# A change to a kernel

A Trainium2 kernel in raw Bass. Each change is traced through the code before it is run; then its result is given, and at the end why.

## The inputs

From the reference program:

~~~python
kernel_name = 'mk_seq_postln_d2_jaxref_r8_6aff57'
~~~

The reference program's inputs, by name, type and shape:

~~~text
L0_attn_x: float32 [2, 512, 512]
L0_attn_codes_attn: int32 [4, 512, 512]
L0_attn_scales_attn: float32 [4, 512, 8]
L0_attn_codes_gu: int32 [2, 1792, 512]
L0_attn_scales_gu: float32 [2, 1792, 8]
L0_attn_codes_down: int32 [512, 1792]
L0_attn_scales_down: float32 [512, 28]
L0_attn_lora_A_h: float32 [6, 16, 512]
L0_attn_lora_A_down: float32 [16, 1792]
L0_attn_lora_B_attn: float32 [4, 512, 16]
L0_attn_lora_B_gu: float32 [2, 1792, 16]
L0_attn_lora_B_down: float32 [512, 16]
L0_ffn_codes: int32 [512, 512]
L0_ffn_absmax: float32 [512, 8]
L0_ffn_lora_A: float32 [64, 512]
L0_ffn_lora_B: float32 [512, 64]
L1_attn_Wqkv: float32 [512, 384]
L1_attn_bqkv: float32 [384]
L1_attn_Wo: float32 [128, 512]
L1_attn_bo: float32 [512]
L1_ffn_A: float32 [64, 16, 512]
L1_ffn_B: float32 [64, 512, 16]
L1_ffn_Wr: float32 [64, 512]
~~~

## The kernel

This version passes the check below. Parts that the changes do not touch are left out, as marked.

~~~python
from contextlib import ExitStack
import concourse.bass as bass
from concourse import mybir
P = 128
H = 512
KT = H // P
TOK = 1024
TT = TOK // P
SEQ = 512
NB = TOK // SEQ
TPB = SEQ // P
FF = 1792
NF = FF // P
QB = 64
RANK = 16
FFN_RANK = 64
HD = 128
EXPERTS, TOPK, ERANK = 64, 16, 16
ER = EXPERTS * ERANK
# ... lines 20 to 34 left out
       0.7229568362236023, 1.0]
def line(sign, a, b):
    slope = sign * (NF4[b] - NF4[a]) / (b - a)
# ... lines 38 to 44 stand in the diff
    chunks += [("g", 0), ("u", 0), ("g", 1), ("u", 1), ("d", 0)]
# ... lines 46 to 52 stand in the diff
SPLIT = [c for c in CHUNKS if c[0] not in "qk"]
SCALED = [c for c in CHUNKS if c[0] not in "qkv"]
RING_CODES = 3
RING_W = 3
RING_PLANE = 3
RING_H = 5
RING_GU = 2
RING_LN = 4
def vector_order():
    order = []
    def lut(c):
        j = CHUNKS.index(c)
        order.append(("lut", c))
        if j and CHUNKS[j - 1] in SPLIT:
# ... lines 67 to 112 stand in the diff
    gi = len(GROUPS) - 1
    for r in range(TT + 6):
        if r < TT:
            order += [("down", gi, t) for t in range(2 * r, min(2 * r + 2, TT))]
            order.append(("stat", 0, r))
# ... lines 118 to 124 left out
        if 0 <= r - 4 < TT:
            order.append(("norm", 1, r - 4))
        if 0 <= r - 5 < TT:
            order.append(("turn", 1, r - 5))
    for b in range(NB):
        order += [("qkv", b), ("vturn", b)]
# ... lines 131 to 147 stand in the diff
    with ExitStack() as ctx:
        bn6 = ctx.enter_context(nc.sbuf_tensor("bn6", [P, RING_LN, 6], F32))
        mv = ctx.enter_context(nc.sbuf_tensor("mv", [P, RING_LN, 2], F32))
# ... lines 151 to 156 stand in the diff
        def sem(name):
            return ctx.enter_context(nc.semaphore(name))
        code = at("code", 0, [P, RING_CODES, 512], I32)
        scale = at("scale", 6, [P, RING_CODES, 512])
# ... lines 161 to 163 left out
        act_f = at("act_f", 30, [P, 2, 512])
        xs = at("xs", 34, [P, KT, TOK])
        x_hi = at("x_hi", 50, [P, KT, TOK], F32R)
        x_lo = at("x_lo", 66, [P, KT, TOK], F32R)
        m1_hi = at("m1_hi", 82, [P, KT, H], F32R)
        m1_lo = at("m1_lo", 90, [P, KT, H], F32R)
        h_hi = at("h_hi", 50, [P, RING_H, TOK], F32R)
        h_lo = at("h_lo", 70, [P, RING_H, TOK], F32R)
# ... lines 172 to 181 stand in the diff
        p4 = at("p4", 141, [P, TOK], F32R)
        a4_hi = at("a4_hi", 205, [P, KT, P], F32R)
        x1_hi = at("x1_hi", 146, [P, KT, TOK], F32R)
        x1_lo = at("x1_lo", 162, [P, KT, TOK], F32R)
        gu_hi = at("gu_hi", 178, [P, RING_GU, 2, KT, P], F32R)
        gu_lo = at("gu_lo", 186, [P, RING_GU, 2, KT, P], F32R)
# ... lines 188 to 190 left out
        lb_qkv = at("lb_qkv", 192, [3 * RANK, 512])
        bu4 = at("bu4", 194, [P, FF], F32R)
        la_d = at("la_d", 201, [P, 512])
# ... lines 194 to 209 stand in the diff
        eb_lo = at("eb_lo", 130, [P, ER // P, H], F32R)
        wqkv_raw = at("wqkv_raw", 194, [P, KT, 3 * HD])
        wout_raw = at("wout_raw", 200, [P, H])
        br_qkv = at("br_qkv", 202, [P, 3])
        wqkv_hi = at("wqkv_hi", 82, [P, KT, 3 * HD], F32R)
        wqkv_lo = at("wqkv_lo", 88, [P, KT, 3 * HD], F32R)
        wout_hi = at("wout_hi", 94, [P, H], F32R)
        wout_lo = at("wout_lo", 96, [P, H], F32R)
# ... lines 218 to 221 left out
        k_hi = at("k_hi", 4, [P, SEQ], F32R)
        k_lo = at("k_lo", 6, [P, SEQ], F32R)
        vT = at("vT", 8, [P, SEQ])
        v_hi = at("v_hi", 10, [P, TPB, HD], F32R)
        v_lo = at("v_lo", 12, [P, TPB, HD], F32R)
# ... lines 227 to 234 stand in the diff
        left1 = at("left1", 24, [P, 2, EXPERTS])
        left2 = at("left2", 24.5, [P, 2, EXPERTS])
        gexp = at("gexp", 25, [P, 2, EXPERTS])
        gate = at("gate", 25.5, [P, 2, EXPERTS])
        sc_qkv = at("sc_qkv", 205, [P, 12, H // QB])
# ... lines 240 to 246 left out
        ginv = at("ginv", 26.75, [P, 2])
        bank = [ctx.enter_context(nc.psum_tensor(f"bank{i}", [P, 512], F32)) for i in range(8)]
# ... lines 249 to 254 stand in the diff
        s_ps = bank[6:8]
        oT_ps = bank[3]
        score_ps = bank[2:4]
        hid_ps = bank[6:8]
# ... lines 259 to 261 left out
        x_in = sem("x_in")
        eye_in = sem("eye_in")
        lora_in = sem("lora_in")
        lorad_in = sem("lorad_in")
        loraf_in = sem("loraf_in")
        bgu_in = sem("bgu_in")
        a4_in = sem("a4_in")
# ... lines 269 to 272 left out
        weight_ready = sem("weight_ready")
        lora_ready = sem("lora_ready")
        lora_added = sem("lora_added")
        eye_mid = sem("eye_mid")
        hi_done = sem("hi_done")
        lo_done = sem("lo_done")
        xhi_done = sem("xhi_done")
        xlo_done = sem("xlo_done")
        m1_ready = sem("m1_ready")
        m1_third = sem("m1_third")
        m1_f = sem("m1_f")
        m1hi_done = sem("m1hi_done")
        m1lo_done = sem("m1lo_done")
        x1_ready = sem("x1_ready")
# ... lines 287 to 290 left out
        bprep_done = sem("bprep_done")
# ... lines 292 to 294 left out
        gate_ready = sem("gate_ready")
        unit_ready = sem("unit_ready")
        silu_done = sem("silu_done")
        h_done = sem("h_done")
        hhi_done = sem("hhi_done")
        hlo_done = sem("hlo_done")
# ... lines 301 to 306 stand in the diff
        norm_done = sem("norm_done")
        turn_ready = sem("turn_ready")
# ... lines 309 to 311 left out
        attn_in = sem("attn_in")
        bo_in = sem("bo_in")
        ea_in = sem("ea_in")
        eb_in = sem("eb_in")
        whi_done = sem("whi_done")
        wlo_done = sem("wlo_done")
# ... lines 318 to 341 left out
        V, T = vector_order(), tensor_order()
        TAIL = tail_order()
        def split_no(c):
            return SPLIT.index(c) + 1
# ... lines 346 to 352 stand in the diff
        n = 0
        for x in TAIL:
            if x[0] in ("turn", "vturn", "pturn", "hturn"):
                turn_no[x] = n
                n += 2 if x[0] == "hturn" else 1
# ... lines 358 to 367 left out
        def dest(c):
# ... lines 369 to 376 left out
            if kind == "d":
                return wd_hi[:, k % RING_H, :], wd_lo[:, k % RING_H, :]
            return wff_hi[:, k, :], wff_lo[:, k, :]
        def shaped(c, w):
            return w.rearrange("p (k o) -> p k o", k=KT) if c[0] in "gu" else w
# ... lines 382 to 404 stand in the diff
                if c in SCALED:
                    i = SCALED.index(c)
                    if i >= RING_CODES:
                        before = CHUNKS.index(SCALED[i - RING_CODES])
                        sp.wait_ge(weight_ready, before + 1)
                    src = scales[i].unsqueeze(1).to_broadcast([2, QB, 512])
                    for g in range(2):
# ... lines 412 to 431 stand in the diff
                sp.dma_start(out[t * P:(t + 1) * P, :], rows[:, t, :]).then_inc(out_done, 16)
            sp.wait_ge(out_done, 16 * TT)
        @block.gpsimd
        def _(pool):
            pool.memset(neg_half[:, :], -0.5).then_inc(neg_half_set, 1)
            mults = 0
            for item in V:
                kind = item[0]
                if kind == "lut":
                    c = item[1]
                    j = CHUNKS.index(c)
                    w = wf[:, j % RING_W, :]
                    pool.wait_ge(lut_step, 6 * (j + 1))
                    if j >= RING_W:
                        before = [x for x in CHUNKS[:j - RING_W + 1] if x in SPLIT]
                        if before:
                            pool.wait_ge(lo_done, split_no(before[-1]))
                        pool.wait_ge(weight_ready, j)
                    pool.tensor_tensor(w, halves[:, j % 2, 0, :], halves[:, j % 2, 1, :],
                                       ALU.subtract).then_inc(diff_done, 1)
                    pool.wait_ge(diff_done, j + 1)
                    done = mult_done if c[0] in "kv" else weight_ready
                    mults += c[0] in "kv"
                    if c in SCALED:
                        i = SCALED.index(c)
                        pool.wait_ge(scale_in[i % RING_CODES], 32 * (i // RING_CODES + 1))
                        pool.tensor_tensor(w, w, scale[:, i % RING_CODES, :], ALU.mult).then_inc(done, 1)
                    else:
# ... lines 460 to 462 left out
                        pool.tensor_tensor(wv, wv, sv.to_broadcast([P, H // QB, QB]), ALU.mult)\
                            .then_inc(done, 1)
                    if c[0] in "kv":
                        pool.wait_ge(mult_done, mults)
                        pool.wait_ge(weight_ready, j)
                        pool.tensor_tensor(w, w, wf[:, (j - 1) % RING_W, :], ALU.add)\
                            .then_inc(weight_ready, 1)
                elif kind == "split":
                    c = item[1]
                    hi, lo = dest(c)
# ... lines 473 to 484 stand in the diff
                    pool.wait_ge(neg_half_set, 1)
                    pool.wait_ge(var_ready, i + 1)
# ... lines 487 to 499 left out
        def _(act):
            act.dma_start(sc_qkv[:, :, :], scales_qkv).then_inc(sqkv_in, 16)
            act.dma_start(ident[:, :], eye).then_inc(eye_in, 16)
            act.dma_start(la_o[:, :], loA_o).then_inc(lora_in, 16)
# ... lines 504 to 514 stand in the diff
                kind = item[0]
                if kind == "lut":
                    c = item[1]
                    j = CHUNKS.index(c)
# ... lines 519 to 523 left out
                    for i, (slope, start, func) in enumerate(steps):
# ... lines 525 to 527 left out
                        nc.scalar.activation(plane[m % RING_PLANE][:, :], src, func, bias=float(start),
                                             scale=float(slope)).then_inc(plane_ready, 1)
                elif kind == "split":
                    c = item[1]
                    j = CHUNKS.index(c)
                    hi, _ = dest(c)
                    act.wait_ge(weight_ready, j + 1)
                    if c in MERGED:
                        act.wait_ge(lora_added, MERGED.index(c) + 1)
                    if c[0] in "gu" and c[1] == 1:
                        act.wait_ge(lora_ready, 2 * KT)
                    if c[0] in "gu" and c[1] >= RING_GU:
                        act.wait_ge(unit_ready, 2 * (c[1] - RING_GU) + 2)
                    if c[0] == "d" and c[1] == 0:
                        act.wait_ge(m1_ready, KT)
                    if c[0] == "d" and c[1] == RING_H - 1:
                        act.wait_ge(p_ready, NB)
# ... lines 545 to 559 stand in the diff
                    act.wait_ge(x1_ready, n + 1)
                    copy(x1_hi[:, o, b * SEQ:(b + 1) * SEQ], mm_ps[n % 4][:, :], x1hi_done)
# ... lines 562 to 568 stand in the diff
                elif kind == "p":
# ... lines 570 to 596 stand in the diff
                    L, t = item[1:]
                    i = turn_no[item]
                    hi = xa_hi if L == 0 else xb_hi
                    act.wait_ge(turn_ready, i + 1)
                    if L == 0:
                        act.wait_ge(lo_done, len(SPLIT))
                    if L == 1:
                        act.wait_ge(down_ready, TT * len(GROUPS))
                    if L == 2:
# ... lines 606 to 612 stand in the diff
                    act.wait_ge(ffn_ready, TT)
                    if b:
                        act.wait_ge(s_ready, TPB * b)
# ... lines 616 to 643 left out
                elif kind == "ot":
                    b = item[1]
                    act.wait_ge(oT_ready, b + 1)
                    if b:
                        act.wait_ge(wo_ready, TPB * b)
# ... lines 649 to 656 left out
                elif kind == "hturn":
                    t, i = item[1], turn_no[item]
                    for c in range(2):
                        act.wait_ge(turn_ready, i + c + 1)
                        if t >= 2 and c == 0:
# ... lines 662 to 667 stand in the diff
                last = None
                for i, (ah, al, bh, bl) in enumerate(terms):
                    for n, (a, b) in enumerate(((ah, bh), (ah, bl), (al, bh))):
                        last = nc.tensor.matmul(ps, a, b, start=start and i == 0 and n == 0,
                                                stop=stop and i == len(terms) - 1 and n == 2)
                return last
            def lora(c):
                i = MERGED.index(c)
                if i:
                    pe.wait_ge(lora_added, i)
                kind, k = c
                if kind == "o":
                    a, b = la_o[:, k * P:(k + 1) * P], lb_o[:, :]
                elif kind == "v":
                    a, b = lb_qkv[:, k * P:(k + 1) * P], la_qkv[:, :]
                elif kind == "d":
                    pe.wait_ge(lorad_in, 32)
                    r = slice(32 * (k // 4), 32 * (k // 4) + RANK)
                    a, b = la_d[r, (k % 4) * P:(k % 4 + 1) * P], lb_d[r, :]
                else:
                    pe.wait_ge(loraf_in, 32)
# ... lines 689 to 702 stand in the diff
            pe.wait_ge(xlo_done, 2 * KT)
            for n in range(NB * KT):
                b, o = n // KT, n % KT
                if n >= 4:
                    pe.wait_ge(x1hi_done, n - 3)
                    pe.wait_ge(xs_done, n - 3)
# ... lines 709 to 715 stand in the diff
                pe.wait_ge(xs_done, NB * KT)
# ... lines 717 to 750 stand in the diff
                pe.wait_ge(lo_done, split_no(("d", last_f)))
                tk = slice(t * P, (t + 1) * P)
                ps = down_bank(gi, t)
                last = product(ps[:, :], [(h_hi[:, f % RING_H, tk], h_lo[:, f % RING_H, tk],
                                           wd_hi[:, f % RING_H, :], wd_lo[:, f % RING_H, :])
                                          for f in GROUPS[gi]], stop=gi > 0)
                if gi == 0:
                    pe.wait_ge(eye_in, 16)
                    for k in range(KT):
                        last = nc.tensor.matmul(ps[:, k * P:(k + 1) * P], xs[:, k, tk], ident[:, :],
                                                start=False, stop=k == KT - 1)
                last.then_inc(down_ready, 1)
# ... lines 763 to 774 stand in the diff
                return last
            def turn_free(i):
# ... lines 777 to 780 left out
            def rows_wait(i):
                if i < 2:
                    pe.wait_ge(h_done, 2 * NF)
                    pe.wait_ge(down_added, TT * (len(GROUPS) - 1))
# ... lines 785 to 787 left out
            for item in TAIL:
# ... lines 789 to 791 left out
                elif kind == "turn":
# ... lines 793 to 796 left out
                    turn(turn_ps[i % 2], rows[:, t, :]).then_inc(turn_ready, 1)
                elif kind == "ffn":
                    t = item[1]
                    rows_wait(rows_no[item])
                    pe.wait_ge(turnlo_done, turn_no[("turn", 0, t)] + 1)
                    pe.wait_ge(turnhi_done, turn_no[("turn", 0, t)] + 1)
                    pe.wait_ge(hi_done, len(SPLIT))
                    pe.wait_ge(lo_done, len(SPLIT))
                    tk = slice(t * P, (t + 1) * P)
                    product(rows_ps[rows_no[item] % 2][:, :],
                            [(xa_hi[:, k, tk], xa_lo[:, k, tk], wff_hi[:, k, :], wff_lo[:, k, :])
                             for k in range(KT)]).then_inc(ffn_ready, 1)
# ... lines 809 to 815 stand in the diff
                        pe.wait_ge(exp_done, TPB * b)
                        pe.wait_ge(qkvhi_done, 3 * b)
                    tk = slice(b * SEQ, (b + 1) * SEQ)
                    for m in range(3):
                        cut = slice(m * HD, (m + 1) * HD)
# ... lines 821 to 823 left out
                elif kind == "vturn":
# ... lines 825 to 827 left out
                    turn(turn_ps[i % 2], vT).then_inc(turn_ready, 1)
# ... lines 829 to 863 left out
                elif kind == "score":
# ... lines 865 to 868 left out
                    pe.wait_ge(attn_in, 64)
                    if t < 2:
                        pe.wait_ge(oTlo_done, NB)
                        pe.wait_ge(qkvhi_done, 3 * NB)
                    else:
                        pe.wait_ge(gate_done, t - 1)
                    tk = slice(t * P, (t + 1) * P)
                    for n, (part, k) in enumerate((part, k) for part in (xb_hi, xb_lo) for k in range(KT)):
                        last = nc.tensor.matmul(score_ps[t % 2][:, 0:EXPERTS], part[:, k, tk].bitcast(F32),
                                                wr[:, k, :], start=n == 0, stop=n == 2 * KT - 1)
                    last.then_inc(score_ready, 1)
                elif kind == "h":
# ... lines 881 to 886 stand in the diff
                        cut = slice(c * 512, (c + 1) * 512)
                        product(hid_ps[c][:, :], [(xb_hi[:, k, tk], xb_lo[:, k, tk], ea_hi[:, k, cut], ea_lo[:, k, cut])
                                                  for k in range(KT)]).then_inc(hid_ready, 1)
                elif kind == "hturn":
                    t, i = item[1], turn_no[item]
                    for c in range(2):
                        turn_free(i + c)
                        pe.wait_ge(hg_done, 2 * t + c + 1)
                        turn(turn_ps[(i + c) % 2], hg[:, t % 2, c * 512:(c + 1) * 512]).then_inc(turn_ready, 1)
                elif kind == "mix":
# ... lines 897 to 901 left out
                    pe.wait_ge(wlo_done, len(late_weights()))
                    product(rows_ps[rows_no[item] % 2][:, :],
                            [(hgT_hi[:, t % 2, m, :], hgT_lo[:, t % 2, m, :], eb_hi[:, m, :], eb_lo[:, m, :])
                             for m in range(ER // P)]).then_inc(mix_ready, 1)
# ... lines 906 to 912 stand in the diff
                kind = item[0]
                if kind == "lut":
                    c = item[1]
                    j = CHUNKS.index(c)
                    src = code[:, j % RING_CODES, :]
                    dve.wait_ge(codes_in[j % RING_CODES], 16 * (j // RING_CODES + 1))
                    for i in range(6):
                        m, side = 6 * j + i, i % 2
                        lines = (UPPER, LOWER)[side]
                        ps, acc = plane[m % RING_PLANE][:, :], half[:, side, :]
# ... lines 923 to 934 left out
                elif kind == "split" and item[1] in MERGED:
# ... lines 936 to 939 left out
                    dve.wait_ge(lora_ready, i + 1)
                    if c[0] != "f":
                        nc.vector.tensor_tensor(w, lora_ps[:, :], w, ALU.add).then_inc(lora_added, 1)
                    else:
# ... lines 944 to 948 left out
                        nc.vector.tensor_tensor(d, d, ident[:, :], ALU.add).then_inc(lora_added, 1)
                elif kind == "xsplit":
                    k, b = item[1] // NB, item[1] % NB
                    tk = slice(b * SEQ, (b + 1) * SEQ)
                    dve.wait_ge(xhi_done, item[1] + 1)
# ... lines 954 to 970 stand in the diff
                    tk = slice(b * SEQ, (b + 1) * SEQ)
                    dve.wait_ge(x1hi_done, n + 1)
                    dve.wait_ge(xlo_done, 2 * KT)
                    low(x1_lo[:, o, tk], mm_ps[n % 4][:, :], x1_hi[:, o, tk], x1lo_done)
                    nc.vector.tensor_tensor(xs[:, o, tk], mm_ps[n % 4][:, :], xs[:, o, tk], ALU.add)\
# ... lines 976 to 1006 stand in the diff
                        nc.vector.tensor_tensor(rows[:, t, :], down_bank(gi, t)[:, :], rows[:, t, :], ALU.add)\
                            .then_inc(down_added, 1)
            for item in TAIL:
                kind = item[0]
                if kind == "down":
                    gi, t = item[1:]
                    n = gi * TT + t
                    dve.wait_ge(down_ready, n + 1)
                    dve.wait_ge(down_added, (gi - 1) * TT + t + 1)
                    nc.vector.tensor_tensor(rows[:, t, :], down_bank(gi, t)[:, :], rows[:, t, :], ALU.add)\
                        .then_inc(down_added, 1)
# ... lines 1018 to 1031 left out
                        nc.vector.scalar_tensor_tensor(src, rows_ps[rows_no[("mix", t)] % 2][:, :], EXPERT_SCALE,
                                                       src, ALU.mult, ALU.add).then_inc(res_done, 1)
# ... lines 1034 to 1158 left out
    for kind, k in CHUNKS:
        cut, blk = slice(k * P, (k + 1) * P), slice(2 * k, 2 * k + 2)
# ... lines 1161 to 1163 left out
        elif kind in "qkv":
            codes.append(ca["qkv".index(kind)][cut])
        elif kind in "gu":
# ... lines 1167 to 1181 left out
    la_d = np.zeros((P, 512), np.float32)
    lb_d = np.zeros((P, 512), np.float32)
# ... lines 1184 to 1196 left out
        loA_gu=tiles(A4.T), loB_gu=np.stack(B4, 1), loA_d=la_d, loB_d=lb_d,
        loA_f=np.asarray(a["L0_ffn_lora_A"]), loB_f=np.asarray(a["L0_ffn_lora_B"]).T,
# ... lines 1199 to 1201 left out
        ex_A=tiles(eA.reshape(ER, H).T),
# ... lines 1203 to 1217 left out
~~~

## The check

Each version is built for the chip and then run in the instruction-level simulator with its race detector on. The run must end, and the outputs must be finite and agree with the reference within bounds. A version can fail by a data race, a semaphore race, a deadlock, NaN or inf, wrong values, a read of memory that it has not written, or a refusal by the build. The simulator fills memory that was never written with NaN and refuses most reads of bytes that still belong to an earlier tile.

## Change 1, to the kernel above

~~~diff
--- before.py
+++ after.py
@@ -38,7 +38,8 @@
     return slope, sign * NF4[a] - slope * a
 UPPER = [line(1, 8, 9), line(1, 10, 11), line(1, 12, 13), line(1, 14, 15)]
 LOWER = [line(-1, 6, 5), line(-1, 4, 3), line(-1, 2, 1), (1.5 * (NF4[0] - NF4[1]), -NF4[0])]
-GROUPS = [range(0, 4), range(4, 8), range(8, 11), range(11, 14)]
+GROUPS = [range(f, f + 2) for f in range(0, NF, 2)]
+FFN_AT = {5 + 2 * k: k for k in range(KT)}
 def chunk_list():
     chunks = [("o", k) for k in range(KT)]
     chunks += [(m, k) for k in range(KT) for m in ("q", "k", "v")]
@@ -46,7 +47,8 @@
     for f in range(1, NF):
         chunks += [("g", f + 1), ("u", f + 1)] if f + 1 < NF else []
         chunks += [("d", f)]
-    return chunks + [("f", k) for k in range(KT)]
+        chunks += [("f", FFN_AT[f])] if f in FFN_AT else []
+    return chunks
 CHUNKS = chunk_list()
 NJ = len(CHUNKS)
 MERGED = [c for c in CHUNKS if c[0] in "ovdf"]
@@ -67,46 +69,52 @@
             order.append(("split", CHUNKS[j - 1]))
     for j in range(16):
         lut(CHUNKS[j])
+    order.extend(("xsplit", i) for i in range(KT))
     lut(("g", 0))
-    order.extend(("m1", i) for i in range(2))
-    order.extend(("xsplit", i) for i in range(2 * KT))
-    order.extend(("m1", i) for i in range(2, KT))
+    order.extend(("m1", i) for i in range(KT))
+    order.extend(("xsplit", i) for i in range(KT, 2 * KT))
     lut(("u", 0))
-    order.extend(("x1", n) for n in range(2))
+    order.extend(("x1", n) for n in range(3))
+    order.append(("bprep", 0))
     lut(("g", 1))
-    order.extend(("x1", n) for n in range(2, 4))
+    order.extend(("x1", n) for n in range(3, 6))
     lut(("u", 1))
-    order.append(("bprep", 0))
-    order.extend(("x1", n) for n in range(4, 8))
+    order.extend(("x1", n) for n in range(6, 8))
     order.extend(("p", b) for b in range(NB))
     for f in range(NF):
-        luts = [("g", f + 1), ("u", f + 1)] if 1 <= f < NF - 1 else []
-        due = [gi for gi in range(len(GROUPS) - 1) if GROUPS[gi][-1] + 1 == f - 1]
-        downs = [("down", due[0], t) for t in range(TT)] if due else []
-        for c in luts:
-            order.extend(downs[:3])
-            del downs[:3]
-            lut(c)
-        order.extend(downs)
-        if f < NF - 1:
-            order.append(("unit", 2 * f))
-            lut(("d", f))
-        else:
-            lut(("d", f))
-            order.append(("unit", 2 * f))
-        order.append(("unit", 2 * f + 1))
-    for k in range(KT):
-        lut(("f", k))
+        downs = downs_beside(f)
+        ahead = [("g", f + 1), ("u", f + 1)] if 1 <= f < NF - 1 else [None, None]
+        for b, c in enumerate(ahead):
+            if c:
+                lut(c)
+            elif f == NF - 1 and b == 0:
+                lut(("d", f))
+            order.append(("silu", 2 * f + b))
+            order.extend(downs[2 * b:2 * b + 1])
+            if b and f < NF - 1:
+                lut(("d", f))
+            if b and f in FFN_AT:
+                lut(("f", FFN_AT[f]))
+            order.append(("h", 2 * f + b))
+            order.extend(downs[2 * b + 1:2 * b + 2])
     order.append(("split", CHUNKS[-1]))
     return order
+def downs_beside(f):
+    g = f // 2 - 1
+    return [("down", g, t) for t in range(4 * (f % 2), 4 * (f % 2) + 4)] if g >= 0 else []
 def tensor_order():
     order = []
     for f in range(NF):
-        order.append(("lora", ("d", f)))
-        order += [("unit", 2 * f), ("unit", 2 * f + 1)]
-        for gi in range(len(GROUPS) - 1):
-            if GROUPS[gi][-1] + 1 == f:
-                order += [("down", gi, t) for t in range(TT)]
+        downs = downs_beside(f)
+        for b in range(NB):
+            order.append(("gate", 2 * f + b))
+            order.extend(downs[2 * b:2 * b + 1])
+            order.append(("up", 2 * f + b))
+            order.extend(downs[2 * b + 1:2 * b + 2])
+            if b == 0:
+                order.append(("lora", ("d", f)))
+            elif f in FFN_AT:
+                order.append(("lora", ("f", FFN_AT[f])))
     return order
 def tail_order():
     order = []
@@ -131,17 +139,21 @@
         order += [("s", b, 0), ("s", b, 1), ("pturn", b, 0), ("s", b, 2), ("pturn", b, 1), ("s", b, 3),
                   ("pturn", b, 2), ("pturn", b, 3), ("ot", b)]
         order += [("wo", TPB * b + i) for i in range(TPB)]
-    for r in range(TT + 5):
+    for r in range(TT + 6):
         if r < TT:
             order.append(("stat", 2, r))
         if 0 <= r - 1 < TT:
             order.append(("norm", 2, r - 1))
         if 0 <= r - 2 < TT:
-            order += [("turn", 2, r - 2), ("score", r - 2), ("h", r - 2)]
+            order.append(("turn", 2, r - 2))
+        if 0 <= r - 4 < TT:
+            order.append(("hturn", r - 4))
         if 0 <= r - 3 < TT:
-            order += [("hturn", r - 3), ("mix", r - 3), ("stat", 3, r - 3)]
+            order += [("score", r - 3), ("h", r - 3)]
         if 0 <= r - 4 < TT:
-            order.append(("norm", 3, r - 4))
+            order += [("mix", r - 4), ("stat", 3, r - 4)]
+        if 0 <= r - 5 < TT:
+            order.append(("norm", 3, r - 5))
     return order
 def build(nc, codes, scales, scales_qkv, eye, xT, loA_o, loB_o, loA_qkv, loB_qkv, loA_gu, loB_gu,
           loA_d, loB_d, loA_f, loB_f, w_qkv, b_qkv, w_o, b_o, ex_A, ex_B, w_r, out):
@@ -151,6 +163,7 @@
         veps = ctx.enter_context(nc.sbuf_tensor("veps", [P, RING_LN], F32))
         rstd = ctx.enter_context(nc.sbuf_tensor("rstd", [P, RING_LN], F32))
         neg_half = ctx.enter_context(nc.sbuf_tensor("neg_half", [P, 1], F32))
+        low_rows = ctx.enter_context(nc.sbuf_tensor("low_rows", [P, 1], F32))
         base = (nc.sbuf_base + 63) // 64 * 64
         def at(name, kb, shape, dt=F32):
             return nc.alloc_sbuf_tensor_at(name, shape, dt, offset=base + int(kb * 1024))
@@ -172,10 +185,10 @@
         rows = at("rows", 98, [P, TT, H])
         bgu_raw = at("bgu_raw", 98, [P, 2, FF])
         a4_raw = at("a4_raw", 112, [P, KT, P])
-        wq_hi = at("wq_hi", 114, [P, KT, H], F32R)
-        wq_lo = at("wq_lo", 122, [P, KT, H], F32R)
-        wo_hi = at("wo_hi", 130, [P, KT, H], F32R)
-        wo_lo = at("wo_lo", 138, [P, KT, H], F32R)
+        wq_hi = at("wq_hi", 146, [P, KT, H], F32R)
+        wq_lo = at("wq_lo", 154, [P, KT, H], F32R)
+        wo_hi = at("wo_hi", 162, [P, KT, H], F32R)
+        wo_lo = at("wo_lo", 170, [P, KT, H], F32R)
         wd_hi = at("wd_hi", 114, [P, RING_H, H], F32R)
         wd_lo = at("wd_lo", 124, [P, RING_H, H], F32R)
         bg4 = at("bg4", 134, [P, FF], F32R)
@@ -194,16 +207,16 @@
         lb_d = at("lb_d", 203, [P, 512])
         a4_lo = at("a4_lo", 132, [P, KT, P], F32R)
         ident = at("ident", 207, [P, P])
-        la_f = at("la_f", 141, [FFN_RANK, 512])
-        lb_f = at("lb_f", 143, [FFN_RANK, 512])
-        wff_hi = at("wff_hi", 146, [P, KT, H], F32R)
-        wff_lo = at("wff_lo", 154, [P, KT, H], F32R)
+        la_f = at("la_f", 90, [FFN_RANK, 512])
+        lb_f = at("lb_f", 92, [FFN_RANK, 512])
+        wff_hi = at("wff_hi", 34, [P, KT, H], F32R)
+        wff_lo = at("wff_lo", 42, [P, KT, H], F32R)
         xa_hi = at("xa_hi", 0, [P, KT, TOK], F32R)
         xa_lo = at("xa_lo", 16, [P, KT, TOK], F32R)
         xb_hi = at("xb_hi", 50, [P, KT, TOK], F32R)
         xb_lo = at("xb_lo", 66, [P, KT, TOK], F32R)
-        ea_raw = at("ea_raw", 34, [P, KT, ER])
-        eb_raw = at("eb_raw", 34, [P, ER // P, H])
+        ea_raw = at("ea_raw", 146, [P, KT, ER])
+        eb_raw = at("eb_raw", 146, [P, ER // P, H])
         ea_hi = at("ea_hi", 162, [P, KT, ER], F32R)
         ea_lo = at("ea_lo", 178, [P, KT, ER], F32R)
         eb_hi = at("eb_hi", 114, [P, ER // P, H], F32R)
@@ -227,8 +240,8 @@
         oT_hi = at("oT_hi", 14, [P, SEQ], F32R)
         oT_lo = at("oT_lo", 16, [P, SEQ], F32R)
         prob = at("prob", 18, [P, 2, SEQ])
-        pT_hi = at("pT_hi", 146, [P, TPB, SEQ], F32R)
-        pT_lo = at("pT_lo", 154, [P, TPB, SEQ], F32R)
+        pT_hi = at("pT_hi", 34, [P, TPB, SEQ], F32R)
+        pT_lo = at("pT_lo", 42, [P, TPB, SEQ], F32R)
         hg = at("hg", 0, [P, 2, ER])
         hgT_hi = at("hgT_hi", 8, [P, 2, ER // P, P], F32R)
         hgT_lo = at("hgT_lo", 16, [P, 2, ER // P, P], F32R)
@@ -249,6 +262,7 @@
         plane = bank[0:RING_PLANE]
         lora_ps = bank[3]
         mm_ps = bank[4:8]
+        unit_ps = bank[4:7]
         turn_ps = bank[0:2]
         rows_ps = bank[4:6]
         qkv_ps = [bank[6], bank[7], bank[2]]
@@ -301,6 +315,7 @@
         down_ready = sem("down_ready")
         down_added = sem("down_added")
         neg_half_set = sem("neg_half_set")
+        low_rows_set = sem("low_rows_set")
         bn_step = sem("bn_step")
         var_ready = sem("var_ready")
         rstd_ready = sem("rstd_ready")
@@ -346,7 +361,7 @@
         def group_of(f):
             return next(i for i, g in enumerate(GROUPS) if f in g)
         def down_bank(gi, t):
-            return mm_ps[t % 4] if gi < len(GROUPS) - 1 else mm_ps[2 + t % 2]
+            return bank[7] if gi < len(GROUPS) - 1 else bank[7 - t % 2]
         def slot_free_down(f):
             return TT * (group_of(f - RING_H) + 1)
         turn_no = {}
@@ -382,23 +397,36 @@
         def late_weights():
             pieces = []
             for k in range(KT):
+                pieces.append((wqkv_raw[:, k, :], wqkv_hi[:, k, :], wqkv_lo[:, k, :], attn_in, 64))
+            pieces.append((wout_raw[:, :], wout_hi[:, :], wout_lo[:, :], attn_in, 64))
+            for k in range(KT):
                 for h in range(ER // 512):
                     cut = slice(h * 512, (h + 1) * 512)
                     pieces.append((ea_raw[:, k, cut], ea_hi[:, k, cut], ea_lo[:, k, cut], ea_in, 16))
-            for k in range(KT):
-                pieces.append((wqkv_raw[:, k, :], wqkv_hi[:, k, :], wqkv_lo[:, k, :], attn_in, 64))
-            pieces.append((wout_raw[:, :], wout_hi[:, :], wout_lo[:, :], attn_in, 64))
             for m in range(ER // P):
                 pieces.append((eb_raw[:, m, :], eb_hi[:, m, :], eb_lo[:, m, :], eb_in, 16))
             return pieces
         N_EA, N_ATTN = KT * (ER // 512), KT + 1
-        late_at = {None: range(N_EA), ("turn", 0, 3): range(N_EA, N_EA + N_ATTN),
-                   ("turn", 1, 2): range(N_EA + N_ATTN, len(late_weights()))}
+        late_at = {x: n for n, x in enumerate([("turn", 0, t) for t in range(3, TT)]
+                                              + [("turn", 1, t) for t in range(TT)]
+                                              + [("s", b, q) for b in range(NB) for q in range(TPB)])}
         block = ctx.enter_context(nc.Block())
         @block.sync
         def _(sp):
             for j, c in enumerate(CHUNKS):
                 s = j % RING_CODES
+                if c == ("o", 3):
+                    sp.dma_start(xs[:, :, :], xT).then_inc(x_in, 16)
+                if c == ("k", 1):
+                    sp.dma_start(bgu_raw[:, :, :], loB_gu).then_inc(bgu_in, 16)
+                    sp.dma_start(a4_raw[:, :, :], loA_gu).then_inc(a4_in, 16)
+                if c == ("k", 2):
+                    sp.dma_start(la_d[:, :], loA_d).then_inc(lorad_in, 16)
+                    sp.dma_start(lb_d[:, :], loB_d).then_inc(lorad_in, 16)
+                if c == ("g", 3):
+                    sp.wait_ge(x1_ready, NB * KT)
+                    sp.dma_start(la_f[:, :], loA_f).then_inc(loraf_in, 16)
+                    sp.dma_start(lb_f[:, :], loB_f).then_inc(loraf_in, 16)
                 if j >= RING_CODES:
                     sp.wait_ge(lut_step, 6 * (j - RING_CODES + 1))
                 sp.dma_start(code[:, s, :], codes[j]).then_inc(codes_in[s], 16)
@@ -412,20 +440,17 @@
                         sp.dma_start(scale[g * QB:(g + 1) * QB, i % RING_CODES, :],
                                      src[g]).then_inc(scale_in[i % RING_CODES], 16)
             sp.wait_ge(unit_ready, 2 * NF)
-            sp.dma_start(la_f[:, :], loA_f).then_inc(loraf_in, 16)
-            sp.dma_start(lb_f[:, :], loB_f).then_inc(loraf_in, 16)
-            sp.wait_ge(down_ready, TT)
-            sp.dma_start(ea_raw[:, :, :], ex_A).then_inc(ea_in, 16)
-            sp.wait_ge(lora_ready, MERGED.index(("d", NF - 1)) + 1)
+            sp.wait_ge(lora_ready, len(MERGED))
             sp.dma_start(wqkv_raw[:, :, :], w_qkv).then_inc(attn_in, 16)
             sp.dma_start(wout_raw[:, :], w_o).then_inc(attn_in, 16)
             sp.dma_start(br_qkv[:, :], b_qkv).then_inc(attn_in, 16)
             sp.dma_start(wr[:, :, :], w_r).then_inc(attn_in, 16)
+            sp.dma_start(ea_raw[:, :, :], ex_A).then_inc(ea_in, 16)
             sp.wait_ge(hhi_done, 2 * NF)
             sp.wait_ge(hlo_done, 2 * NF)
             sp.dma_start(bo_rows[:, :], b_o.to_broadcast([P, H])).then_inc(bo_in, 16)
-            sp.wait_ge(whi_done, N_EA)
-            sp.wait_ge(wlo_done, N_EA)
+            sp.wait_ge(whi_done, N_ATTN + N_EA)
+            sp.wait_ge(wlo_done, N_ATTN + N_EA)
             sp.dma_start(eb_raw[:, :, :], ex_B).then_inc(eb_in, 16)
             for t in range(TT):
                 sp.wait_ge(norm_done, norm_no[(3, t)] + 1)
@@ -473,12 +498,18 @@
                     pool.wait_ge(hi_done, split_no(c))
                     w = wf[:, CHUNKS.index(c) % RING_W, :]
                     pool.tensor_tensor(lo, shaped(c, w), hi.bitcast(F32), ALU.subtract).then_inc(lo_done, 1)
+                elif kind == "h":
+                    n = item[1]
+                    f, b = n // NB, n % NB
+                    hs = slice(b * SEQ, (b + 1) * SEQ)
+                    pool.wait_ge(hhi_done, n + 1)
+                    pool.tensor_tensor(h_lo[:, f % RING_H, hs], act_f[:, n % 2, :],
+                                       h_hi[:, f % RING_H, hs].bitcast(F32), ALU.subtract).then_inc(hlo_done, 1)
             def late(item):
-                for n in late_at.get(item, ()):
-                    raw, hi, lo, _, _ = late_weights()[n]
-                    pool.wait_ge(whi_done, n + 1)
+                if item in late_at:
+                    raw, hi, lo, _, _ = late_weights()[late_at[item]]
+                    pool.wait_ge(whi_done, late_at[item] + 1)
                     pool.tensor_tensor(lo, raw, hi.bitcast(F32), ALU.subtract).then_inc(wlo_done, 1)
-            late(None)
             for item in TAIL:
                 if item[0] == "stat":
                     i = stat_no[item[1:]]
@@ -504,11 +535,6 @@
             act.dma_start(lb_o[:, :], loB_o).then_inc(lora_in, 16)
             act.dma_start(la_qkv[:, :], loA_qkv).then_inc(lora_in, 16)
             act.dma_start(lb_qkv[:, :], loB_qkv).then_inc(lora_in, 16)
-            act.dma_start(xs[:, :, :], xT).then_inc(x_in, 16)
-            act.dma_start(la_d[:, :], loA_d).then_inc(lorad_in, 16)
-            act.dma_start(lb_d[:, :], loB_d).then_inc(lorad_in, 16)
-            act.dma_start(bgu_raw[:, :, :], loB_gu).then_inc(bgu_in, 16)
-            act.dma_start(a4_raw[:, :, :], loA_gu).then_inc(a4_in, 16)
             def copy(dst, src, done):
                 nc.scalar.activation(dst, src, ACT.Copy).then_inc(done, 1)
             for item in V:
@@ -545,15 +571,16 @@
                     if c[0] == "d" and c[1] >= RING_H:
                         act.wait_ge(down_ready, slot_free_down(c[1]))
                     if c[0] == "f":
-                        act.wait_ge(unit_ready, 2 * NF)
+                        act.wait_ge(down_ready, TT)
                     copy(hi, shaped(c, wf[:, j % RING_W, :]), hi_done)
                 elif kind == "xsplit":
                     k, b = item[1] // NB, item[1] % NB
                     act.wait_ge(x_in, 16)
                     copy(x_hi[:, k, b * SEQ:(b + 1) * SEQ], xs[:, k, b * SEQ:(b + 1) * SEQ], xhi_done)
                 elif kind == "m1":
-                    act.wait_ge(m1_f, item[1] + 1)
-                    copy(m1_hi[:, item[1], :], act_f[:, item[1] % 2, :], m1hi_done)
+                    act.wait_ge(m1_ready, KT)
+                    nc.scalar.activation(m1_hi[:, item[1], :], mm_ps[item[1]][:, :], ACT.Copy, scale=1.0 / 3.0)\
+                        .then_inc(m1hi_done, 1)
                 elif kind == "x1":
                     n = item[1]
                     b, o = n // KT, n % KT
@@ -562,7 +589,7 @@
                 elif kind == "bprep":
                     act.wait_ge(bgu_in, 16)
                     act.wait_ge(a4_in, 16)
-                    act.wait_ge(m1_ready, KT)
+                    act.wait_ge(weight_ready, 16)
                     copy(bg4[:, :], bgu_raw[:, 0, :], bprep_hi)
                     copy(bu4[:, :], bgu_raw[:, 1, :], bprep_hi)
                     copy(a4_hi[:, :, :], a4_raw[:, :, :], bprep_hi)
@@ -570,27 +597,27 @@
                     b = item[1]
                     act.wait_ge(p_ready, b + 1)
                     copy(p4[:, b * SEQ:(b + 1) * SEQ], mm_ps[b][:, :], phi_done)
-                elif kind == "unit":
+                elif kind == "silu":
                     n = item[1]
-                    f, b = n // NB, n % NB
                     act.wait_ge(gate_ready, n + 1)
                     if n >= 2:
                         act.wait_ge(hlo_done, n - 1)
-                    nc.scalar.activation(act_f[:, n % 2, :], mm_ps[2 * (n % 2)][:, :], ACT.Silu)\
+                    nc.scalar.activation(act_f[:, n % 2, :], unit_ps[2 * n % 3][:, :], ACT.Silu)\
                         .then_inc(silu_done, 1)
+                elif kind == "h":
+                    n = item[1]
+                    f, b = n // NB, n % NB
                     act.wait_ge(h_done, n + 1)
                     if f >= RING_H:
                         act.wait_ge(down_ready, slot_free_down(f))
                     copy(h_hi[:, f % RING_H, b * SEQ:(b + 1) * SEQ], act_f[:, n % 2, :], hhi_done)
             def late(item):
-                for n in late_at.get(item, ()):
-                    raw, hi, lo, arrived, count = late_weights()[n]
+                if item in late_at:
+                    raw, hi, lo, arrived, count = late_weights()[late_at[item]]
                     act.wait_ge(arrived, count)
                     act.wait_ge(unit_ready, 2 * NF)
-                    if item:
-                        act.wait_ge(down_ready, TT * len(GROUPS))
+                    act.wait_ge(down_ready, TT * len(GROUPS))
                     copy(hi, raw, whi_done)
-            late(None)
             for item in TAIL:
                 kind = item[0]
                 if kind == "turn":
@@ -606,7 +633,6 @@
                         act.wait_ge(qkv_ready, 3 * NB)
                     copy(hi[:, :, t * P:(t + 1) * P],
                          turn_ps[i % 2][:, :].rearrange("p (k c) -> p k c", k=KT), turnhi_done)
-                    late(item)
                 elif kind == "qkv":
                     b = item[1]
                     act.wait_ge(attn_in, 64)
@@ -662,6 +688,7 @@
                             act.wait_ge(mix_ready, t - 1)
                         copy(hgT_hi[:, t % 2, c * 4:(c + 1) * 4, :],
                              turn_ps[(i + c) % 2][:, :].rearrange("p (k c) -> p k c", k=4), turnhi_done)
+                late(item)
         @block.tensor
         def _(pe):
             def product(ps, terms, start=True, stop=True):
@@ -689,14 +716,24 @@
                     a, b = la_f[:, k * P:(k + 1) * P], lb_f[:, :]
                 nc.tensor.matmul(lora_ps[:, :], a, b, start=True, stop=True).then_inc(lora_ready, 1)
             pe.wait_ge(lora_in, 64)
-            for c in MERGED[:2 * KT]:
+            for c in MERGED[:KT + 1]:
                 lora(c)
-            pe.wait_ge(hi_done, split_no(("v", KT - 1)))
-            pe.wait_ge(lo_done, split_no(("v", KT - 1)))
-            for i in range(KT):
-                cut = slice(i * P, (i + 1) * P)
-                product(mm_ps[i][:, :], [(wq_hi[:, k, cut], wq_lo[:, k, cut], wo_hi[:, k, :], wo_lo[:, k, :])
-                                         for k in range(KT)]).then_inc(m1_ready, 1)
+            pe.wait_ge(eye_in, 16)
+            for k in range(KT):
+                pe.wait_ge(hi_done, split_no(("v", k)))
+                pe.wait_ge(lo_done, split_no(("v", k)))
+                for i in range(KT):
+                    cut = slice(i * P, (i + 1) * P)
+                    last = product(mm_ps[i][:, :], [(wq_hi[:, k, cut], wq_lo[:, k, cut],
+                                                     wo_hi[:, k, :], wo_lo[:, k, :])],
+                                   start=k == 0, stop=k == KT - 1)
+                    if k == 0:
+                        for _ in range(3):
+                            nc.tensor.matmul(mm_ps[i][:, cut], ident[:, :], ident[:, :], start=False, stop=False)
+                    if k == KT - 1:
+                        last.then_inc(m1_ready, 1)
+                if k < KT - 1:
+                    lora(("v", k + 1))
             pe.wait_ge(m1hi_done, KT)
             pe.wait_ge(m1lo_done, KT)
             pe.wait_ge(xhi_done, 2 * KT)
@@ -709,7 +746,7 @@
                 cut, tk = slice(o * P, (o + 1) * P), slice(b * SEQ, (b + 1) * SEQ)
                 product(mm_ps[n % 4][:, :], [(m1_hi[:, k, cut], m1_lo[:, k, cut], x_hi[:, k, tk], x_lo[:, k, tk])
                                              for k in range(KT)]).then_inc(x1_ready, 1)
-            pe.wait_ge(bprep_done, 5)
+            pe.wait_ge(bprep_done, 3)
             for b in range(NB):
                 pe.wait_ge(x1hi_done, NB * KT)
                 pe.wait_ge(x1lo_done, NB * KT)
@@ -717,34 +754,33 @@
                 tk = slice(b * SEQ, (b + 1) * SEQ)
                 product(mm_ps[b][:, :], [(a4_hi[:, k, :], a4_lo[:, k, :], x1_hi[:, k, tk], x1_lo[:, k, tk])
                                          for k in range(KT)]).then_inc(p_ready, 1)
-            def unit(n):
+            def unit(n, g):
                 f, b = n // NB, n % NB
+                m = 2 * n + g
                 tk = slice(b * SEQ, (b + 1) * SEQ)
-                if n < 2:
+                if m < 3:
                     pe.wait_ge(phi_done, NB)
                     pe.wait_ge(plo_done, NB)
+                elif g == 0:
+                    pe.wait_ge(h_done, n - 1)
                 else:
-                    pe.wait_ge(h_done, n - 1)
-                downs = sum(1 for x in T[:T.index(("unit", n))] if x[0] == "down")
-                if downs:
-                    pe.wait_ge(down_added, downs)
-                s = f % RING_GU
-                for g, b4, done in ((0, bg4, gate_ready), (1, bu4, unit_ready)):
-                    pe.wait_ge(hi_done, split_no(("gu"[g], f)))
-                    pe.wait_ge(lo_done, split_no(("gu"[g], f)))
-                    ps = mm_ps[2 * (n % 2) + g][:, :]
-                    product(ps, [(gu_hi[:, s, g, k, :], gu_lo[:, s, g, k, :], x1_hi[:, k, tk], x1_lo[:, k, tk])
-                                 for k in range(KT)], stop=False)
-                    nc.tensor.matmul(ps, b4[:, f * P:(f + 1) * P], p4[:, tk], start=False, stop=True)\
-                        .then_inc(done, 1)
+                    pe.wait_ge(silu_done, n)
+                pe.wait_ge(hi_done, split_no(("gu"[g], f)))
+                pe.wait_ge(lo_done, split_no(("gu"[g], f)))
+                s, ps = f % RING_GU, unit_ps[m % 3][:, :]
+                product(ps, [(gu_hi[:, s, g, k, :], gu_lo[:, s, g, k, :], x1_hi[:, k, tk], x1_lo[:, k, tk])
+                             for k in range(KT)], stop=False)
+                nc.tensor.matmul(ps, (bg4, bu4)[g][:, f * P:(f + 1) * P], p4[:, tk], start=False, stop=True)\
+                    .then_inc((gate_ready, unit_ready)[g], 1)
             def down(gi, t):
                 n = gi * TT + t
                 last_f = GROUPS[gi][-1]
-                deep = 4 if gi < len(GROUPS) - 1 else 2
-                if t < deep:
-                    pe.wait_ge(h_done, min(2 * (last_f + 2), 2 * NF))
-                else:
-                    pe.wait_ge(down_added, n - deep + 1)
+                if gi == len(GROUPS) - 1 and t == 1:
+                    pe.wait_ge(h_done, 2 * NF)
+                elif gi == len(GROUPS) - 1 and t > 1:
+                    pe.wait_ge(down_added, n - 1)
+                elif n:
+                    pe.wait_ge(down_added, n)
                 pe.wait_ge(hhi_done, 2 * last_f + 2)
                 pe.wait_ge(hlo_done, 2 * last_f + 2)
                 pe.wait_ge(hi_done, split_no(("d", last_f)))
@@ -763,12 +799,10 @@
             for item in T:
                 if item[0] == "lora":
                     lora(item[1])
-                elif item[0] == "unit":
-                    unit(item[1])
+                elif item[0] == "down":
+                    down(item[1], item[2])
                 else:
-                    down(item[1], item[2])
-            for k in range(KT):
-                lora(("f", k))
+                    unit(item[1], item[0] == "up")
             def turn(ps, src):
                 for k in range(4):
                     last = nc.tensor.transpose(ps[:, k * P:(k + 1) * P], src[:, k * P:(k + 1) * P], ident[:, :])
@@ -809,7 +843,7 @@
                 elif kind == "qkv":
                     b = item[1]
                     pe.wait_ge(turnlo_done, turn_no[("turn", 1, TPB * b + TPB - 1)] + 1)
-                    pe.wait_ge(wlo_done, N_EA + N_ATTN)
+                    pe.wait_ge(wlo_done, N_ATTN)
                     pe.wait_ge(down_added, TT * len(GROUPS))
                     pe.wait_ge(lut_step, 6 * NJ)
                     if b:
@@ -881,6 +915,7 @@
                     t = item[1]
                     tk = slice(t * P, (t + 1) * P)
                     pe.wait_ge(exp_done, TT)
+                    pe.wait_ge(wlo_done, N_ATTN + N_EA)
                     for c in range(2):
                         if t:
                             pe.wait_ge(hg_done, 2 * (t - 1) + c + 1)
@@ -906,7 +941,8 @@
         @block.vector
         def _(dve):
             eye_mids = 0
-            bn_steps = 0
+            for g in range(4):
+                dve.memset(low_rows[32 * g:32 * g + 32, :], -float(g % 2)).then_inc(low_rows_set, 1)
             def low(dst, src, hi, done):
                 nc.vector.tensor_tensor(dst, src, hi.bitcast(F32), ALU.subtract).then_inc(done, 1)
             for item in V:
@@ -954,17 +990,10 @@
                     low(x_lo[:, k, tk], xs[:, k, tk], x_hi[:, k, tk], xlo_done)
                 elif kind == "m1":
                     i = item[1]
-                    dve.wait_ge(m1_ready, i + 1)
-                    dve.wait_ge(eye_in, 16)
-                    if i >= 2:
-                        dve.wait_ge(m1lo_done, i - 1)
-                    f = act_f[:, i % 2, :]
-                    nc.vector.tensor_scalar(f, mm_ps[i][:, :], 1.0 / 3.0, None, ALU.mult).then_inc(m1_third, 1)
-                    dve.wait_ge(m1_third, i + 1)
-                    d = f[:, i * P:(i + 1) * P]
-                    nc.vector.tensor_tensor(d, d, ident[:, :], ALU.add).then_inc(m1_f, 1)
                     dve.wait_ge(m1hi_done, i + 1)
-                    low(m1_lo[:, i, :], f, m1_hi[:, i, :], m1lo_done)
+                    nc.vector.scalar_tensor_tensor(m1_lo[:, i, :], mm_ps[i][:, :], 1.0 / 3.0,
+                                                   m1_hi[:, i, :].bitcast(F32), ALU.mult, ALU.subtract)\
+                        .then_inc(m1lo_done, 1)
                 elif kind == "x1":
                     n = item[1]
                     b, o = n // KT, n % KT
@@ -976,31 +1005,29 @@
                         .then_inc(xs_done, 1)
                 elif kind == "bprep":
                     dve.wait_ge(bprep_hi, 3)
+                    dve.wait_ge(low_rows_set, 4)
                     for g, b4 in enumerate((bg4, bu4)):
-                        for r in (32, 96):
-                            low(b4[r:r + 32, :], bgu_raw[r:r + 32, g, :], b4[r:r + 32, :], bprep_done)
+                        nc.vector.scalar_tensor_tensor(b4[:, :], b4[:, :].bitcast(F32), low_rows[:, :],
+                                                       bgu_raw[:, g, :], ALU.mult, ALU.add)\
+                            .then_inc(bprep_done, 1)
                     low(a4_lo[:, :, :], a4_raw[:, :, :], a4_hi[:, :, :], bprep_done)
                 elif kind == "p":
                     b = item[1]
                     tk = slice(b * SEQ, (b + 1) * SEQ)
                     dve.wait_ge(phi_done, b + 1)
                     low(p4[64:128, tk], mm_ps[b][64:128, :], p4[64:128, tk], plo_done)
-                elif kind == "unit":
+                elif kind == "h":
                     n = item[1]
-                    f, b = n // NB, n % NB
-                    tk = slice(b * SEQ, (b + 1) * SEQ)
                     a = act_f[:, n % 2, :]
                     dve.wait_ge(silu_done, n + 1)
                     dve.wait_ge(unit_ready, n + 1)
-                    nc.vector.tensor_tensor(a, a, mm_ps[2 * (n % 2) + 1][:, :], ALU.mult).then_inc(h_done, 1)
-                    dve.wait_ge(hhi_done, n + 1)
-                    low(h_lo[:, f % RING_H, tk], a, h_hi[:, f % RING_H, tk], hlo_done)
+                    nc.vector.tensor_tensor(a, a, unit_ps[(2 * n + 1) % 3][:, :], ALU.mult).then_inc(h_done, 1)
                 elif kind == "down":
                     gi, t = item[1:]
                     n = gi * TT + t
                     dve.wait_ge(down_ready, n + 1)
                     if gi == 0:
-                        dve.wait_ge(bprep_done, 5)
+                        dve.wait_ge(bprep_done, 3)
                         nc.vector.tensor_copy(rows[:, t, :], down_bank(gi, t)[:, :]).then_inc(down_added, 1)
                     else:
                         dve.wait_ge(down_added, (gi - 1) * TT + t + 1)
~~~

### Trace

1. The hunks, in order.
 - Orders: GROUPS becomes 7 pairs; FFN_AT = {5:0, 7:1, 9:2, 11:3}; the f chunks move among the d chunks; V and T are rebuilt with silu/h, gate/up and interleaved downs.
 - Tail: hturn(r-4) goes before score/h(r-3), and the loop has one more round.
 - SBUF: `low_rows` is new. wq/wo move to 146-178 KB, la_f/lb_f to 90-94, wff to 34-50, ea_raw/eb_raw to 146-162 and pT to 34-50.
 - PSUM: unit_ps is banks 4-6; downs use bank 7, and the last group uses 7 and 6.
 - Late weights: reordered, one piece per tail item.
 - DMA: xs, bgu, a4 and la_d issues move to SP; la_f, already on SP, is issued earlier there.
 - Pool computes h_lo. m1 accumulates by k and adds the identity on PE. bprep uses scalar_tensor_tensor, with 3 counts.

2. Do the V luts follow CHUNKS? At f=0, d0 comes after silu 1. At f=1 the order is g2, u2, d1. At f=5 it is g6, u6, d5, f0, and CHUNKS has g6, u6, d5, f0. At f=13 it is d13 alone, with its split appended last. MERGED runs o0-3, v0-3, d0..d5, f0, d6, d7, f1 and so on; T issues lora d5 at b=0 and lora f0 after b=1, then d6. PE issues `MERGED[:KT + 1]`, then v1-v3. `lora_added, i` therefore counts the same sequence.

3. m1. For each k PE waits for split v(k), then issues lora v(k+1); DVE's split v(k+1) waits on that lora, so no cycle forms. Each of banks 4-7 holds its own group: start at k=0, stop at k=3. The three ident matmuls come after the k=0 matmul that set the bits, so they add 3I, and `scale=1.0 / 3.0` turns this into I. m1_lo is PSUM/3 - m1_hi, with one PSUM operand, which is legal. DVE follows `m1hi_done, i + 1`, and ACT waits `m1_ready, KT`. While DVE reads bank i, ACT may read bank i+1: different banks.

4. The removed DVE wait on eye_in: who now orders DVE's ident add for the f chunks? PE waits `eye_in, 16` before m1, ACT waits m1_ready, and DVE waits m1hi_done before any f split. The chain closes it.

5. wq/wo at 146-178 lie under x1_hi/x1_lo. ACT writes x1 only after `x1_ready, n + 1`, whose matmul follows all m1 products on PE; MATMULs complete in program order by the Trainium skill's TensorE page. bg4 at 134-141 no longer shares bytes with wo. a4_hi at 205 lies on sc_qkv; `weight_ready, 16` covers the 4 o chunks plus 12 qkv chunks. a4_lo at 132-134 is wd_lo slot 4, and d4 still waits `p_ready, NB`.

6. bprep: the scalar is -0.0 in quadrants 0 and 2, giving raw rounded on the F32R output, and -1 in quadrants 1 and 3, giving raw - hi. The memsets start at 0, 32, 64 and 96, and DVE waits `low_rows_set, 4`. All SBUF inputs start at partition 0. Increments: two plus a4_lo, 3 in total, as PE and the gi=0 downs expect. rows over bgu_raw waits for those 3.

7. unit banks, m = 2n+g. Gate n reuses the bank of m-3 = 2n-3, the up of n-2; `h_done, n - 1` covers units 0..n-2. Up n reuses 2n-2, the gate of n-1; `silu_done, n` covers it. m=0,1,2 wait phi/plo, which drains banks 4 and 5; bank 6 was drained before p. DVE reads (2n+1)%3, matching up. At n=5 the gate is bank 10%3=1 and the up 11%3=2, on both sides.

8. Downs: f=2 handles group 0 t=0-3, and f=13 handles group 5 t=4-7. Each waits `down_added, n` on bank 7. n=0 has no wait, but x1's bank 7 was freed by x1hi, x1lo and xs_done of 8. In the last group, t=0 waits 48; t=1 in bank 6 waits `h_done, 2 * NF`; t=2 waits 49, so t=0 is out. rows_wait has 28 and 8·6=48, which frees banks 4-5.

9. Is there a cycle among PE, DVE and ACT? At f=2 PE runs gate4, down0, up4, down1, lora d2, gate5, down2, up5, down3. DVE runs lut g3 (split d1), down0, h4, down1, lut u3, down2, lut d2, h5, down3. Down0 needs hhi/hlo of 4, units 0-3, done at f=1. gate5 needs h_done 4. up5 needs silu 4. Split u(f) sits at lut d(f-1), before up(2f). Split g(f+1) waits `unit_ready` 2f, units already past. No cycle.

10. h ring: slot f=7 needs group_of(2)=1, so 16 downs, done in f=4,5; f=9 needs 24, done in f=6,7. Pool's h_lo follows hhi_done, so it inherits ACT's slot wait. act_f reuse: silu n waits `hlo_done, n - 1`.

11. wff over xs: ACT's f split waits `down_ready, TT`, after every xs read of group 0. la_f over m1_lo: SP waits `x1_ready, NB * KT` at g3, and x1 needs only chunks through u1, so SP does not stall the pipeline. pT over wff: ACT waited `ffn_ready, TT` at qkv.

12. Late pieces: 4+1+8+8 = 21; items 5+8+8 = 21. qkv waits 5, h waits 13, mix waits 21. ea_raw over x1 follows unit_ready 28; wqkv_lo over la_f follows `lora_ready, len(MERGED)`. eb_raw waits 13/13, reached at turn(1,7), before the first s item. Pool's call of `late(item)` is in left-out lines. If it sat inside a turn-only branch, the s pieces would never count; nothing printed shows that. The removed `bn_steps = 0` likewise has no printed use.

13. Tail: hturn(t-1) now precedes h(t), and its hg came a round earlier. Ring of 4 LN slots: two stats a round, each normed one round later, as the order gives. turn_no and rows_no are recomputed from TAIL.

14. Space: `low_rows` adds 4 bytes a partition before rounding to 64. The listed small tensors take 96+32+16+16+4+4 = 168 bytes, or 256 if each is padded to 32 bytes. ident ends at 207.5 KiB = 212480; plus 256 that is 212736, below 212992. A nonzero initial base is not shown.

15. Riskiest accesses: bank 7's single-buffered downs, closed by `down_added, n`, and the wff overwrite of xs, closed by `down_ready, TT`. No fault follows from the printed lines; the residual risk lies in the left-out Pool late call and bn_steps. The forecast is a pass.

Verdict before the run: it passes the check (chance of passing: 82 in 100).

### Result

The version passed the check.

## Why change 1 passed

A near version failed with a data race:

~~~text
RaceCondition: Serialization hazard (Pool instruction with Q7 core 2 writing SBUF partitions 32-47 then Pool instruction with Q7 core 0 writing SBUF partitions 32-47): the earlier instruction is Pool instruction #5 and engine Pool is only synchronized with Pool instructions through #4 when the current instruction issues; two Q7 cores both reading, or both writing, the same 16 SBUF partitions at the same time can corrupt data and hang the Pool engine (seen on trn2 hardware). Make the Pool engine wait for the earlier instruction's completion before it issues the current one.
Earlier instruction:
[cut]
~~~

From that version to this one:

~~~diff
--- before.py
+++ after.py
@@ -88,7 +88,9 @@
             if c:
                 lut(c)
+            elif f == NF - 1 and b == 0:
+                lut(("d", f))
             order.append(("silu", 2 * f + b))
             order.extend(downs[2 * b:2 * b + 1])
-            if b:
+            if b and f < NF - 1:
                 lut(("d", f))
             if b and f in FFN_AT:
@@ -138,5 +140,5 @@
                   ("pturn", b, 2), ("pturn", b, 3), ("ot", b)]
         order += [("wo", TPB * b + i) for i in range(TPB)]
-    for r in range(TT + 5):
+    for r in range(TT + 6):
         if r < TT:
             order.append(("stat", 2, r))
@@ -144,9 +146,13 @@
             order.append(("norm", 2, r - 1))
         if 0 <= r - 2 < TT:
-            order += [("turn", 2, r - 2), ("score", r - 2), ("h", r - 2)]
+            order.append(("turn", 2, r - 2))
+        if 0 <= r - 4 < TT:
+            order.append(("hturn", r - 4))
         if 0 <= r - 3 < TT:
-            order += [("hturn", r - 3), ("mix", r - 3), ("stat", 3, r - 3)]
+            order += [("score", r - 3), ("h", r - 3)]
         if 0 <= r - 4 < TT:
-            order.append(("norm", 3, r - 4))
+            order += [("mix", r - 4), ("stat", 3, r - 4)]
+        if 0 <= r - 5 < TT:
+            order.append(("norm", 3, r - 5))
     return order
 def build(nc, codes, scales, scales_qkv, eye, xT, loA_o, loB_o, loA_qkv, loB_qkv, loA_gu, loB_gu,
@@ -454,6 +460,4 @@
         def _(pool):
             pool.memset(neg_half[:, :], -0.5).then_inc(neg_half_set, 1)
-            for g in range(4):
-                pool.memset(low_rows[32 * g:32 * g + 32, :], -float(g % 2)).then_inc(low_rows_set, 1)
             mults = 0
             for item in V:
@@ -938,5 +942,6 @@
         def _(dve):
             eye_mids = 0
-            bn_steps = 0
+            for g in range(4):
+                dve.memset(low_rows[32 * g:32 * g + 32, :], -float(g % 2)).then_inc(low_rows_set, 1)
             def low(dst, src, hi, done):
                 nc.vector.tensor_tensor(dst, src, hi.bitcast(F32), ALU.subtract).then_inc(done, 1)
~~~

The riskiest place is the set-up of `low_rows`: four memsets on 32-partition slices, `low_rows[32 * g:32 * g + 32, :]`, issued one after another with no wait between them. The near version ran them on Pool, behind the `neg_half` memset. In a Pool compute instruction the Q7 cores are counted from the operand's start partition. A slice starting at 0 therefore uses cores 0 and 1, core 1 on 16-31; a slice starting at 32 uses core 0 on 32-47.

The message names Pool instruction #5, core 2 writing 32-47, then core 0 writing 32-47. Core 2 on 32-47 fits an operand starting at 0 and wider than 32 partitions, so the earlier one is likely the `neg_half[:, :]` memset and the later one likely the g=1 slice. The bytes differ; the rule, stated by the message, concerns the same 16 partitions.

This version has `dve.memset(low_rows[32 * g:32 * g + 32, :], ...)`, so Q7 cores take no part. Pool keeps only the full-height `neg_half` memset. The reader of `low_rows` is ordered by `dve.wait_ge(low_rows_set, 4)`, matching four increments. The other hunks between the two versions, which reorder the last d chunk and the tail in this version, do not bear on this message.

The trace in hindsight. The forecast was right, but no step asked which engine issues the four memsets or why that matters. Step 6 came nearest: its starts 0, 32, 64, 96 and the count of 4 recount correctly, yet it closed on starts and the semaphore, without the Q7 rule.

Step 13 claims more than the print shows with "turn_no and rows_no are recomputed from TAIL". The printed loop shows only turn_no filled; the making of rows_no is left out.

Recounted and sound: 21 late pieces against 21 items, waits 5, 13 and 21, `bprep_done` 3, and 28 and 48 before the tail. Step 12's doubt about Pool's late call and `bn_steps` rested on left-out lines, and step 14's on an initial base that is not shown; the pass settles both for the checker. The chip was not run.

To carry over. When a change adds small memsets on partition slices, check which engine issues them: on Pool, map Q7 cores from each operand's start partition and look for an unwaited earlier Pool instruction in which a different core writes the same 16 partitions.
